# Graph layer with RMS norm, then a top-2 mixture-of-experts feed-forward

A Trainium2 kernel in raw Bass, and a series of changes to it. Each change is traced through the code, then its result is given.

The first half walks `G` groups of 512 tokens: DVE and ACT normalise `xs`, PE aggregates over the adjacency blocks and runs two layers, and Pool raises variances to a power and scatters each token's `payload` row into per-expert regions of `rows`. The second half takes tiles of 128 slots: SP loads each tile into one of `RING` rows of `slot_rows`, DVE normalises it, PE, ACT and DVE run the expert, and Pool writes the result. First-choice tiles go to `forwarded`, and second-choice tiles add to them and go to `out`. All engines run their own streams, and counted semaphores such as `agg_copied`, `agg_r_ready`, `y_ready` and `added[r]` order every hand-over. The scales of `rrms_rows` travel through DRAM in `spread`, a store followed by a broadcast load.

## The inputs

The reference program's inputs, by name, type and shape:

~~~text
x: float32 [128, 64, 128]
adj: float32 [128, 64, 64]
L0_gnn_epsilon: float32 []
L0_gnn_W1: float32 [128, 512]
L0_gnn_b1: float32 [512]
L0_gnn_rms_weight: float32 [512]
L0_gnn_W2: float32 [512, 128]
L0_gnn_b2: float32 [128]
L0_ffn_Wg: float32 [128, 8]
L0_ffn_bg: float32 [8]
L0_ffn_W1: float32 [8, 128, 512]
L0_ffn_b1: float32 [8, 512]
L0_ffn_W2: float32 [8, 512, 128]
L0_ffn_b2: float32 [8, 128]
~~~

## The kernel

This version passes the check below. Parts that the changes do not touch are left out, as marked.

~~~python
from contextlib import ExitStack
import numpy as np
import concourse.bass as bass
from concourse import mybir
F32 = mybir.dt.float32
BF16 = mybir.dt.bfloat16
I32 = mybir.dt.int32
U32 = mybir.dt.uint32
ALU = mybir.AluOpType
ACT = mybir.ActivationFunctionType
AX = mybir.AxisListType
P = 128
JT = 4
GROUP = JT * P
SLOTS = 128
TOP_K = 2
RING = 16
BLOCKS = 4
LN_EPS = 1e-5
RMS_EPS = 1e-6
EARLY_GROUPS = 12
SECOND_GROUPS = 4
STATS_FROM = 5
TOKEN, PLACE, WEIGHT, MEAN, RSTD, X2 = 0, 1, 2, 4, 5, 6
WID = X2 + P
FWD = WID + P
class Chain:
    def __init__(self, engine, sem):
        self.engine, self.sem, self.n = engine, sem, 0
    def link(self, instruction):
        self.n += 1
        instruction.then_inc(self.sem, 1)
        self.engine.wait_ge(self.sem, self.n)
def moe_gnn(nc, x, x_t, adj_t, epsilon, g_w1, g_b1, vectors, g_w2, g_b2, f_wg, f_bg, f_w1, f_w2, f_b2, out):
    T, D = out.shape
    H = g_w1.shape[1]
    E = f_wg.shape[1]
    NODES = 64
    C = H // P
    G = T // GROUP
    KE = TOP_K * E
    ZW = P + E
    PAY = X2 + ZW
    REGION = T + SLOTS
    DUMMY = E * REGION
    TILES = (T + E * (SLOTS - 1)) // SLOTS
    NT = TOP_K * TILES
    EARLY = (EARLY_GROUPS * GROUP - E * (SLOTS - 1)) // SLOTS
    SECONDS = (SECOND_GROUPS * GROUP - E * (SLOTS - 1)) // SLOTS
    BLOCK = 2 * C * P + C + P
    OB1, OB2, OW2 = C * P, C * P + C, C * P + C + P
    NV = vectors.shape[0]
    GRW, GB2, FB1 = 0, C, C + 1
    XT_RING, ADJ_RING = 4, 8
    AHEAD = 4
    assert EARLY >= RING + KE and D == P and C == 4 and G > 8 and SLOTS == P
    with ExitStack() as ctx:
        def sb(name, shape, dt=F32):
            return ctx.enter_context(nc.sbuf_tensor(name, shape, dt))
        def sem(name):
            return ctx.enter_context(nc.semaphore(name))
        rows = [nc.dram_tensor(f"dispatched_rows{k}", (DUMMY + SLOTS, WID), F32).ap() for k in range(TOP_K)]
        forwarded = nc.dram_tensor("forwarded_rows", (DUMMY + SLOTS, FWD), F32).ap()
        rrms_rows = nc.dram_tensor("rrms_rows", (2, GROUP), F32).ap()
# ... lines 65 to 137 left out
        passed = sb("passed", [P, KE])
        skipped = sb("skipped", [P, KE])
        tile_expert = sb("tile_expert", [P, TOP_K])
        tile_row = sb("tile_row", [P, TOP_K])
        over = sb("over", [P, TOP_K])
        early_expert = sb("early_expert", [P, TOP_K], I32)
        early_row = sb("early_row", [P, TOP_K], I32)
        expert_tab = sb("expert_tab", [P, TOP_K], I32)
        row_tab = sb("row_tab", [P, TOP_K], I32)
        slot_rows = sb("slot_rows", [P, RING, FWD])
        slot_n = sb("slot_n", [P, AHEAD + 1, P])
        slot_t = sb("slot_t", [P, 2, SLOTS])
        gelu_t = sb("gelu_t", [P, 2, C, SLOTS])
        y_bias = sb("y_bias", [P, 2, P])
        rrms_all = slot_rows[:, 8:12, :].rearrange("p r w -> p (r w)")[:, 0:GROUP]
        ps = ctx.enter_context(nc.psum_tensor("ps", [P, 8, 512], F32))
        H_BANKS, X2_BANK, AGG_BANK, QR_BANK, SM_BANK = 3, 3, 5, 6, 7
        PR, TO = 64, 192
        SPREAD_FROM = 3
        LAST_GATE, LAST_RANKS, LAST_FIRSTS = 9, 9, 11
        SECONDS_FROM = 3
        TURN_BANK, Y_BANK, FH_BANKS = 5, X2_BANK, 3
        x_loaded = [sem(f"x_loaded{g}") for g in range(G)]
        adj_loaded = [sem(f"adj_loaded{g}") for g in range(G)]
        xt_loaded = [sem(f"xt_loaded{g}") for g in range(G)]
        w1_loaded = sem("w1_loaded")
        b1_loaded = sem("b1_loaded")
        eps_loaded = sem("eps_loaded")
        gate_loaded = sem("gate_loaded")
        w2_loaded = sem("w2_loaded")
        experts_loaded = sem("experts_loaded")
        pool_consts = sem("pool_consts")
        setup_pe = sem("setup_pe")
        setup_act = sem("setup_act")
# ... lines 172 to 192 left out
        rrms_stored = sem("rrms_stored")
        rrms_spread = sem("rrms_spread")
        agg_r_ready = sem("agg_r_ready")
        h_done = sem("h_done")
# ... lines 197 to 217 left out
        tables_ready = sem("tables_ready")
        slots_loaded = [sem(f"slots_loaded{r}") for r in range(RING)]
        slots_normed = sem("slots_normed")
        slots_turned = sem("slots_turned")
        slots_copied = sem("slots_copied")
        block_ready = sem("block_ready")
        fh_done = sem("fh_done")
        gelu_ready = sem("gelu_ready")
        y_done = sem("y_done")
        y_chain = sem("y_chain")
        y_ready = sem("y_ready")
        added = [sem(f"added{r}") for r in range(RING)]
        prior_loaded = [sem(f"prior_loaded{i}") for i in range(SECONDS)]
        def q_bank(g):
            return 2 if g == 1 else QR_BANK
        def live(g):
            return 0 <= g < G
        def after(engine, semaphore, value):
            if value >= 1:
                engine.wait_ge(semaphore, value)
        def cols(g):
            return slice(g * JT, (g + 1) * JT)
        def rstd1_of(g):
            return rstd1[:, cols(g)] if g < STATS_FROM else powers[:, g - STATS_FROM + 1, 2, :]
        def mean_sq_of(g):
            return powers_in[:, g - 1, 0, :] if g else mean_sq0[:]
        def rrms_of(g, j):
            return powers[:, g - 1, 0, j:j + 1] if g else rrms0[:, j:j + 1]
        def expert_of(engine, i):
            if i < EARLY:
                place = early_expert[i:i + 1, 0:1]
            elif i < TILES:
                place = expert_tab[i - EARLY:i - EARLY + 1, 0:1]
            elif i < TILES + SECONDS:
                place = early_expert[i - TILES:i - TILES + 1, 1:2]
            else:
                place = expert_tab[i - TILES - SECONDS:i - TILES - SECONDS + 1, 1:2]
            return engine.value_load(place, min_val=0, max_val=(E - 1) * BLOCK)
        def row_of(engine, i):
            if i < EARLY:
                place = early_row[i:i + 1, 0:1]
            elif i < TILES:
                place = row_tab[i - EARLY:i - EARLY + 1, 0:1]
            elif i < TILES + SECONDS:
                place = early_row[i - TILES:i - TILES + 1, 1:2]
            else:
                place = row_tab[i - TILES - SECONDS:i - TILES - SECONDS + 1, 1:2]
            return engine.value_load(place, min_val=0, max_val=DUMMY)
        block = ctx.enter_context(nc.Block())
        @block.sync
        def _(sp):
            def load_x(g):
                sp.dma_start(xs[:, cols(g), :], x[:, cols(g), :]).then_inc(x_loaded[g], 16)
            def load_adj(g):
                sp.dma_start(adj_in[:, g % ADJ_RING, :, :], adj_t[:, cols(g), :]).then_inc(adj_loaded[g], 16)
            def load_xt(g):
                sp.dma_start(xs_t[:, g % XT_RING, :],
                             x_t[:, g * GROUP:(g + 1) * GROUP]).then_inc(xt_loaded[g], 16)
            load_x(0)
            load_adj(0)
            sp.wait_ge(x_loaded[0], 16)
            for g in range(1, G):
                load_x(g)
                if g < ADJ_RING:
                    load_adj(g)
                if g == 1:
                    sp.dma_start(w2e[:, :, 0:P], g_w2.rearrange("(c p) d -> p c d", p=P)).then_inc(w2_loaded, 16)
                    sp.dma_start(bg_all[:], f_bg.to_broadcast([P, E])).then_inc(w2_loaded, 16)
                if g <= XT_RING:
                    load_xt(g - 1)
            for e in range(E):
# ... lines 289 to 291 left out
                             f_w2[e].rearrange("(c p) d -> p c d", p=P)).then_inc(experts_loaded, 16)
                sp.dma_start(blk[:, OB2:OB2 + P],
                             f_b2[e:e + 1, :].to_broadcast([P, P])).then_inc(experts_loaded, 16)
            def spread(g):
                sp.wait_ge(agg_r_ready, g)
                sp.wait_ge(rrms_raised, g)
                sp.dma_start(rrms_rows[g % 2].rearrange("(p j) -> p j", j=JT),
                             powers[:, g - 1, 0, :]).then_inc(rrms_stored, 16)
                sp.wait_ge(rrms_stored, 16 * (g - SPREAD_FROM + 1))
                sp.dma_start(rrms_all, rrms_rows[g % 2:g % 2 + 1, :].to_broadcast([P, GROUP])).then_inc(rrms_spread, 16)
            for g in range(XT_RING, G):
                if g + XT_RING < G:
                    sp.wait_ge(adj_ready, g + XT_RING - ADJ_RING + 1)
                    load_adj(g + XT_RING)
                sp.wait_ge(l2_done, g - XT_RING + 1)
                load_xt(g)
                if g - 2 >= SPREAD_FROM:
                    spread(g - 2)
            spread(G - 2)
            sp.wait_ge(pool_consts, 5)
            sp.dma_start(rows[0][DUMMY:DUMMY + SLOTS, :], pad_rows[:, 0:WID]).then_inc(padded, 16)
            sp.dma_start(forwarded[DUMMY:DUMMY + SLOTS, :], pad_rows[:]).then_inc(padded, 16)
            def pad(g):
                end = sp.value_load(region_end[0:1, g:g + 1], min_val=0, max_val=DUMMY - SLOTS)
                if g < E:
                    sp.dma_start(rows[0][bass.ds(end, SLOTS), :], pad_rows[:, 0:WID]).then_inc(padded, 16)
                else:
                    sp.dma_start(forwarded[bass.ds(end, SLOTS), :], pad_rows[:]).then_inc(padded, 16)
            def load_slots(i):
                r = i % RING
                if i >= RING:
                    sp.wait_ge(added[r], 16 * (i // RING))
                first = row_of(sp, i)
                if i < TILES + SECONDS:
                    sp.dma_start(slot_rows[:, r, 0:WID],
                                 rows[i // TILES][bass.ds(first, SLOTS), :]).then_inc(slots_loaded[r], 16)
                else:
                    sp.dma_start(slot_rows[:, r, :],
                                 forwarded[bass.ds(first, SLOTS), :]).then_inc(slots_loaded[r], 16)
                return first
            def load_prior(i, first):
                sp.dma_start(slot_rows[:, i % RING, WID:FWD],
                             forwarded[bass.ds(first, SLOTS), WID:FWD]).then_inc(prior_loaded[i - TILES], 16)
            sp.wait_ge(early_table_ready, 1)
            sp.wait_ge(early_dispatched, 16 * JT * EARLY_GROUPS)
            for i in range(RING):
                if i < 4:
                    sp.wait_ge((h_done, h_done, prefix_done, l2_done)[i],
                               (C * (G - 2) + 1, C * (G - 1), G - 2, G - 1)[i])
                elif i < 6:
                    sp.wait_ge(h_done, (C * (G - 1) + 1, C * G)[i - 4])
                else:
                    sp.wait_ge(slots_normed, i - 5)
                load_slots(i)
                if i == 0:
                    spread(G - 1)
            for i in range(RING, EARLY):
                load_slots(i)
                if i == EARLY - 2 * E:
                    sp.wait_ge(ends_ready, 1)
                if i >= EARLY - 2 * E and i % 2 == 0:
                    pad((i - (EARLY - 2 * E)) // 2)
            sp.wait_ge(tables_ready, 1)
            sp.wait_ge(padded, 16 * (E + TOP_K))
            sp.wait_ge(late_dispatched, 16 * JT * (G - EARLY_GROUPS))
# ... lines 357 to 362 left out
            firsts = [load_slots(i) for i in range(TILES, TILES + SECONDS)]
            for i in range(TILES + SECONDS - RING, TILES):
                sp.wait_ge(added[i % RING], 16 * (i // RING + 1))
            for i in range(TILES, TILES + SECONDS, 2):
                load_slots(SECONDS + TILES + (i - TILES) // 2)
                load_prior(i, firsts[i - TILES])
                load_prior(i + 1, firsts[i + 1 - TILES])
            for i in range(TILES + SECONDS + SECONDS // 2, NT):
                load_slots(i)
            for r in range(RING):
                sp.wait_ge(added[r], 16 * len(range(r, NT, RING)))
        @block.gpsimd
        def _(pool):
# ... lines 376 to 390 left out
            def pow_ln1(g):
                pool.wait_ge(var1_ready, g + 1)
                pool.tensor_tensor(rstd1[:, cols(g)], var1[:, cols(g)], neg_half[:, 0:JT],
                                   ALU.pow).then_inc(rstd1_ready, 1)
            def pow_rms0():
                pool.wait_ge(ms_ready, 1)
                pool.tensor_tensor(rrms0[:], mean_sq0[:], neg_half[:, 0:JT], ALU.pow).then_inc(rrms_ready, 1)
            def pow_rms(g):
                pool.wait_ge(ms_ready, g + 1)
                pool.tensor_tensor(powers[:, g - 1, 0, :], powers_in[:, g - 1, 0, :], neg_half[:, 0:JT],
                                   ALU.pow).then_inc(rrms_raised, 1)
            def pow_norms(s):
                last = 3 if live(s + STATS_FROM - 1) else 2
                pool.wait_ge(var2_ready, s)
                if last > 2:
                    pool.wait_ge(var1_ready, s + STATS_FROM)
                pool.tensor_tensor(powers[:, s, 1:last, :], powers_in[:, s, 1:last, :],
                                   neg_half[:, 0:(last - 1) * JT].rearrange("p (a j) -> p a j", j=JT),
                                   ALU.pow).then_inc(powers_ready, 1)
            def dispatch(g, j, k):
                if k == 1:
                    signal = second_dispatched
                else:
                    signal = early_dispatched if g < EARLY_GROUPS else late_dispatched
                pool.wait_ge(rows_ready, g + 1)
                pool.wait_ge(rstd_stored, g + 1)
                pool.indirect_dma_start(
                    rows[k], bass.IndirectOffsetOnAxis(row_idx[:, g, j * TOP_K + k:j * TOP_K + k + 1], 0),
                    payload[:, g * JT + j, 0:WID], None).then_inc(signal, 16)
            def second(n):
                dispatch(n // JT, n % JT, 1)
            def write_tile(i):
                r = i % RING
                pool.wait_ge(y_ready, i + 1)
                if i < TILES:
                    place = bass.IndirectOffsetOnAxis(slot_rows[:, r, PLACE:PLACE + 1].bitcast(I32), 0)
                    pool.indirect_dma_start(forwarded, place, slot_rows[:, r, :], None, bounds_check=DUMMY - 1,
                                            oob_is_err=False).then_inc(added[r], 16)
                else:
                    token = bass.IndirectOffsetOnAxis(slot_rows[:, r, TOKEN:TOKEN + 1].bitcast(I32), 0)
                    pool.indirect_dma_start(out, token, slot_rows[:, r, WID:FWD], None, bounds_check=T - 1,
                                            oob_is_err=False).then_inc(added[r], 16)
            pow_ln1(0)
            pow_ln1(1)
            pool.iota(tile_no[:], [[1, 1]], base=0, channel_multiplier=1,
                      allow_small_or_imprecise_dtypes=True)
            pool.memset(pad_rows[:, TOKEN:PLACE + 1].bitcast(I32), DUMMY)
            pool.iota(payload[:, :, TOKEN].bitcast(I32), [[P, G * JT]], base=0,
                      channel_multiplier=1).then_inc(pool_consts, 1)
            pow_rms0()
            pow_ln1(2)
            pow_rms(1)
            pow_ln1(3)
            pow_ln1(4)
            for s in range(1, G + 1):
                if live(s + 1):
                    pow_rms(s + 1)
                if 0 <= s - SECONDS_FROM < G - SECONDS_FROM:
                    second(s - SECONDS_FROM)
                if s < G:
                    pow_norms(s)
                if live(s - 2):
                    if s == G:
                        pool.wait_ge(fh_done, 6)
                    dispatch(s - 2, 0, 0)
                    if s == G:
                        pow_norms(s)
                        pool.wait_ge(fh_done, 8)
                    elif live(s + 2):
                        pool.wait_ge(q_done, s + 3)
                    else:
                        pool.wait_ge(h_done, C * (s + 1))
                    dispatch(s - 2, 1, 0)
                    if s < G:
                        pool.wait_ge(l2_done, s + 1)
                    else:
                        pool.wait_ge(fh_done, 10)
                    dispatch(s - 2, 2, 0)
                    if s + 1 < G:
                        pool.wait_ge(h_done, C * (s + 1) + 1)
                    else:
                        pool.wait_ge(fh_done, 2 if s < G else 12)
                    dispatch(s - 2, 3, 0)
            for i in range(NT):
                if LAST_FIRSTS <= i < LAST_FIRSTS + JT:
                    dispatch(G - 1, i - LAST_FIRSTS, 0)
                if 0 <= (i - RING) // 4 < SECOND_GROUPS * JT - (G - SECONDS_FROM) and i % 4 == RING % 4:
                    second(G - SECONDS_FROM + (i - RING) // 4)
                write_tile(i)
        @block.tensor
        def _(pe):
            def bank(b, first, width):
                return ps[:, b, first:first + width]
            def busy(count):
                for _ in range(count):
                    pe.matmul(bank(SM_BANK, 0, P), ones[:], ones[:], start=True, stop=True)
            def setup_w1_t():
                pe.wait_ge(setup_dve, 1)
                for c in range(C):
                    mm = pe.transpose(bank(1, c * P, P), w1b[:, c * P:(c + 1) * P], ident[:])
                mm.then_inc(setup_pe, 1)
            def setup_quad():
                pe.wait_ge(setup_act, 1)
                for c in range(C):
                    mm = pe.matmul(bank(2, 0, P), w1b_t[:, c, :], w1b_t[:, c, :],
                                   start=(c == 0), stop=(c == C - 1))
                mm.then_inc(setup_pe, 1)
            def setup_turns():
                pe.wait_ge(gate_loaded, 32)
                pe.matmul(bank(4, 0, E), ones[:], wg[:], start=True, stop=True).then_inc(setup_pe, 1)
                pe.transpose(bank(3, 0, NV), vec_rows[:], ident[0:NV, 0:NV]).then_inc(setup_pe, 1)
            def setup_w2_t():
                pe.wait_ge(w2_loaded, 32)
                pe.wait_ge(setup_dve, 4)
                for c in range(C):
                    mm = pe.transpose(bank(3, c * P, P), w2e[:, c, 0:P], ident[:])
                mm.then_inc(setup_pe, 1)
            def setup_gate():
                pe.wait_ge(setup_act, 3)
                pe.wait_ge(setup_dve, 4)
                for c in range(C):
                    mm = pe.matmul(bank(4, c * E, E), w2_t[:, c, :], ident_wg[:, P:ZW], start=True, stop=True)
                mm.then_inc(setup_pe, 1)
# ... lines 514 to 529 left out
            def sum_squares(g):
                pe.wait_ge(prod_ready, g + 1)
                for j in range(JT):
                    mm = pe.transpose(bank(q_bank(g), j * P, P), prod[:, j * P:(j + 1) * P], ident[:])
                mm.then_inc(ms_done, 1)
            def spread(g):
                if g == 0:
                    pe.wait_ge(rrms_ready, 1)
                else:
                    pe.wait_ge(rrms_raised, g)
                for j in range(JT):
                    mm = pe.transpose(bank(QR_BANK, j * P, P), rrms_of(g, j).to_broadcast([P, P]), ident[:])
                mm.then_inc(spread_done, 1)
# ... lines 543 to 551 left out
            def x2_part(j):
                return bank(X2_BANK + j % 2, j // 2 * ZW, ZW)
            def residual(s, j):
                pe.matmul(x2_part(j), xs_t[:, s % XT_RING, j * P:(j + 1) * P], ident_wg[:],
                          start=True, stop=False)
            def second_layer(s, j):
                for c in range(C):
                    if j == 0:
                        pe.wait_ge(hidden_ready, C * s + c + 1)
                    mm = pe.matmul(x2_part(j), hidden[:, c, j * P:(j + 1) * P], w2e[:, c, :],
                                   start=False, stop=(c == C - 1))
                return mm
            def prefix(g):
# ... lines 565 to 567 left out
                W = JT * KE
# ... lines 569 to 627 left out
            def turn(i):
                pe.wait_ge(slots_normed, i + 1)
                after(pe, slots_copied, i - 1)
                pe.transpose(bank(TURN_BANK + i % 2, 0, P), slot_n[:, i % (AHEAD + 1), :], ident[:]).then_inc(slots_turned, 1)
# ... lines 632 to 667 left out
        def _(act):
            act.dma_start(b1_row, g_b1).then_inc(b1_loaded, 16)
            act.dma_start(w1g, g_w1).then_inc(w1_loaded, 16)
            act.dma_start(eps_col[:], epsilon.to_broadcast([P, 1])).then_inc(eps_loaded, 16)
            act.wait_ge(pool_consts, 2)
            act.activation(table_warm[:], ones[:, 0:1], ACT.Silu)
# ... lines 674 to 678 left out
            def turn_w1():
                act.wait_ge(setup_pe, 2)
                act.copy(spare[:, 3 * H:4 * H], ps[:, 1, :]).then_inc(setup_act, 1)
            def take_quad():
                act.wait_ge(setup_pe, 3)
                act.activation(quad[:], ps[:, 2, 0:P], ACT.Copy, scale=1.0 / H).then_inc(setup_act, 1)
            def turn_w2():
                act.wait_ge(setup_pe, 6)
                act.copy(spare[:, 4 * H:5 * H], ps[:, 3, :]).then_inc(setup_act, 1)
            def silu(s, c):
                act.wait_ge(h_done, C * s + c + 1)
                if c == 0:
                    after(act, l2_done, s)
                act.activation(hidden[:, c, :], ps[:, (C * s + c) % H_BANKS, :], ACT.Silu,
                               scale=vec_cols[:, GRW + c:GRW + c + 1]).then_inc(hidden_ready, 1)
            def bias_xt(g):
                act.wait_ge(xt_loaded[g], 16)
                act.activation(xs_t[:, g % XT_RING, :], xs_t[:, g % XT_RING, :], ACT.Identity,
                               bias=vec_cols[:, GB2:GB2 + 1]).then_inc(xt_biased, 1)
            def take_x2(g):
                act.wait_ge(l2_done, g + 1)
                for h in range(2):
                    act.copy(payload[:, g * JT + h:(g + 1) * JT:2, X2:PAY],
                             ps[:, X2_BANK + h, 0:2 * ZW].rearrange("p (j w) -> p j w", j=2)).then_inc(x2_ready, 1)
            def tanh(g):
                act.wait_ge(gap_ready, g + 1)
                act.wait_ge(powers_ready, g + 1)
                act.copy(payload[:, cols(g), RSTD], powers[:, g + 1, 1, :]).then_inc(rstd_stored, 1)
                act.activation(half_tanh[:, cols(g)], gap[:, cols(g)], ACT.Tanh, scale=0.5).then_inc(tanh_ready, 1)
            def copy_agg(g):
                act.wait_ge(agg_done, g + 1)
                after(act, agg_r_ready, g - 2)
                act.activation(agg[:, g % 3, :], ps[:, AGG_BANK, :], ACT.Identity,
                               bias=ones[:, 0:1]).then_inc(agg_copied, 1)
            def norm1(g):
                act.wait_ge(shift_ready, g + 1)
                after(act, xn_ready, g)
                after(act, agg_done, g - 2)
                for j in range(JT):
                    m = act.activation(xn[:, g % 3, j, :], xs[:, g * JT + j, :], ACT.Identity,
                                       bias=xn_shift[:, g % 2, j:j + 1], scale=rstd1_of(g)[:, j:j + 1])
                m.then_inc(xn_ready, 1)
            norm1(0)
            turn_w1()
            copy_agg(0)
            take_quad()
            norm1(1)
            turn_w2()
            copy_agg(1)
            act.wait_ge(setup_dve, 4)
            bias_xt(0)
            for s in range(G):
                for c in range(C):
                    silu(s, c)
                if s == 0:
                    norm1(2)
                    copy_agg(2)
                elif live(s + 2):
                    copy_agg(s + 2)
                if live(s + 3):
                    norm1(s + 3)
                if live(s + 1):
                    bias_xt(s + 1)
                if s == G - 1:
                    act.activation(table_warm[:], ones[:, 0:1], ACT.Gelu)
                if live(s - 1):
                    tanh(s - 1)
                take_x2(s)
            def copy_slots(i):
                act.wait_ge(slots_turned, i + 1)
                after(act, fh_done, 2 * (i - 1))
                act.copy(slot_t[:, i % 2, :], ps[:, TURN_BANK + i % 2, 0:SLOTS]).then_inc(slots_copied, 1)
            def gelu(i):
                after(act, y_done, i - 1)
                for c in range(C):
                    act.wait_ge(fh_done, 2 * i + c // 2 + 1)
                    act.activation(gelu_t[:, i % 2, c, :],
                                   ps[:, (2 * i + c // 2) % FH_BANKS, c % 2 * SLOTS:(c % 2 + 1) * SLOTS], ACT.Gelu,
                                   bias=block_w[:, i % BLOCKS, OB1 + c:OB1 + c + 1]).then_inc(gelu_ready, 1)
# ... lines 758 to 765 left out
        def _(dve):
# ... lines 767 to 772 left out
            def stats1_of(g):
                dve.wait_ge(x_loaded[g], 16)
                for j in range(JT):
                    m = dve.bn_stats(stats1[:, j, :], xs[:, g * JT + j, :])
                ln1.link(m)
                for j in range(JT):
                    m = dve.bn_aggr(mv1[:, g * JT + j, :], stats1[:, j, :])
                ln1.link(m)
                var = var1[:, cols(g)] if g < STATS_FROM else powers_in[:, g - STATS_FROM + 1, 2, :]
                dve.tensor_scalar(var, mv1[:, cols(g), 1], LN_EPS, None, ALU.add).then_inc(var1_ready, 1)
            def norm1(g):
                if g < STATS_FROM:
                    dve.wait_ge(rstd1_ready, g + 1)
                else:
                    dve.wait_ge(powers_ready, g - STATS_FROM + 1)
                after(dve, xn_ready, g - 1)
                dve.scalar_tensor_tensor(xn_shift[:, g % 2, :], mv1[:, cols(g), 0], -1.0, rstd1_of(g),
                                         ALU.mult, ALU.mult).then_inc(shift_ready, 1)
            def place_adj(g):
                dve.wait_ge(adj_loaded[g], 16)
                after(dve, agg_done, g - 3)
                for h in range(P // NODES):
                    half = slice(h * NODES, (h + 1) * NODES)
                    m = dve.tensor_tensor(
                        adj_blocks[half, g % 4, :, half], adj_in[half, g % ADJ_RING, :, :],
                        eps_ident[half, half].rearrange("p (a n) -> p a n", a=1).to_broadcast([NODES, JT, NODES]),
                        ALU.add)
                m.then_inc(adj_ready, 1)
            def product(g):
                dve.wait_ge(q_done, g + 1)
                after(dve, ms_done, g)
                dve.tensor_tensor(prod[:], agg[:, g % 3, :], ps[:, q_bank(g), :], ALU.mult).then_inc(prod_ready, 1)
            def mean_square(g):
                dve.wait_ge(ms_done, g + 1)
                squares.link(dve.tensor_reduce(sum_sq[:], ps[:, q_bank(g), :].rearrange("p (j d) -> p j d", j=JT),
                                               AX.X, ALU.add))
                dve.tensor_scalar(mean_sq_of(g), sum_sq[:], RMS_EPS, RMS_EPS,
                                  ALU.add, ALU.max).then_inc(ms_ready, 1)
            def scale_agg(g):
                after(dve, h_done, C * (g - 1))
                if g < SPREAD_FROM:
                    dve.wait_ge(spread_done, g + 1)
                    dve.tensor_tensor(agg_r[:, g % 2, :], agg[:, g % 3, :], ps[:, QR_BANK, :],
                                      ALU.mult).then_inc(agg_r_ready, 1)
                else:
                    dve.wait_ge(rrms_spread, 16 * (g - SPREAD_FROM + 1))
                    dve.tensor_tensor(agg_r[:, g % 2, :].rearrange("p (j q) -> p j q", j=JT),
                                      agg[:, g % 3, :].rearrange("p (j q) -> p j q", j=JT),
                                      rrms_all.rearrange("p (q j) -> p j q", j=JT),
                                      ALU.mult).then_inc(agg_r_ready, 1)
            def stats2_of(g):
                dve.wait_ge(x2_ready, 2 * (g + 1))
                for j in range(JT):
                    m = dve.bn_stats(stats2[:, j, :], payload[:, g * JT + j, X2:X2 + P])
                ln2.link(m)
            def moments2_of(g):
                mine = payload[:, cols(g), :]
                for j in range(JT):
                    m = dve.bn_aggr(payload[:, g * JT + j, MEAN:RSTD + 1], stats2[:, j, :])
# ... lines 832 to 834 left out
            def gate_scores(g):
                dve.wait_ge(powers_ready, g + 1)
                rstd2 = powers[:, g + 1, 1, :].rearrange("p (j a) -> p j a", a=1)
                gate.link(dve.tensor_tensor(scaled[:], payload[:, cols(g), X2 + P:PAY],
                                            rstd2.to_broadcast([P, JT, E]), ALU.mult))
                gate.link(dve.tensor_tensor(logits[:], scaled[:],
                                            bg_all[:].rearrange("p (a e) -> p a e", a=1).to_broadcast([P, JT, E]),
                                            ALU.add))
            def gate_top(g):
                for j in range(JT):
                    m = dve.max(top_vals[:, j, :], logits[:, j, :])
                gate.link(m)
            def gate_index(g):
                for j in range(JT):
                    m = dve.max_index(top_idx[:, j, :], top_vals[:, j, :], logits[:, j, :])
                gate.link(m)
            def gate_choice(g):
                dve.tensor_tensor(gap[:, cols(g)], top_vals[:, :, 0], top_vals[:, :, 1],
                                  ALU.subtract).then_inc(gap_ready, 1)
                gate.link(dve.tensor_copy(top_no[:], top_idx[:, :, 0:TOP_K]))
# ... lines 855 to 862 left out
            def rank_rows(g):
                dve.wait_ge(prefix_done, g + 1)
                ranks.link(dve.tensor_tensor(
                    row_cand[:], ps[:, SM_BANK, PR:PR + JT * KE].rearrange("p (j g) -> p j g", j=JT),
                    next_row[:].rearrange("p (a g) -> p a g", a=1).to_broadcast([P, JT, KE]), ALU.add))
                dve.tensor_tensor(next_row[:], next_row[:], ps[:, SM_BANK, TO:TO + KE],
                                  ALU.add).then_inc(prefix_used, 1)
                ranks.link(dve.tensor_tensor(
                    row_cand[:], row_cand[:], chosen[:, g % 2, :].rearrange("p (j g) -> p j g", j=JT), ALU.mult))
            def place_rows(g):
                ranks.link(dve.tensor_reduce(
                    row_f[:], row_cand[:].rearrange("p j (k e) -> p (j k) e", k=TOP_K), AX.X, ALU.add))
                dve.wait_ge(tanh_ready, g + 1)
                for k in range(TOP_K):
                    dve.tensor_scalar(payload[:, cols(g), WEIGHT + k], half_tanh[:, cols(g)], 0.5 - k, 0.5,
                                      ALU.mult, ALU.add)
                dve.tensor_copy(payload[:, cols(g), PLACE].bitcast(I32),
                                row_f[:].rearrange("p (j k) -> p j k", k=TOP_K)[:, :, 1])
                dve.tensor_copy(row_idx[:, g, :], row_f[:]).then_inc(rows_ready, 1)
            def setup_w1():
                dve.wait_ge(setup_pe, 1)
                setup.link(dve.scalar_tensor_tensor(w1b[:], ps[:, 0, :], 1.0 / D, w1g, ALU.mult, ALU.add))
# ... lines 885 to 899 left out
            def setup_w2():
                dve.wait_ge(w2_loaded, 32)
                dve.wait_ge(setup_pe, 7)
                setup.link(dve.tensor_copy(w2e[:, :, P:ZW], ps[:, 4, 0:C * E].rearrange("p (c e) -> p c e", c=C)))
            tables = Chain(dve, table_chain)
            def early_counts(k):
                ks = slice(k * E, (k + 1) * E)
                tables.link(dve.tensor_copy(early_next[:, ks], next_row[:, ks]))
# ... lines 908 to 923 left out
            def by_choice(table):
                return table[:].rearrange("p (k e) -> p k e", k=TOP_K)
# ... lines 926 to 946 left out
            def ends():
                tables.link(dve.tensor_copy(region_end[:], next_row[:]))
                dve.tensor_tensor(tiles_f[:], next_row[:], region_base[:], ALU.subtract).then_inc(ends_ready, 1)
# ... lines 950 to 956 left out
            def last_tables_2():
                dve.tensor_scalar(skip[:], tiles_f[:], -float(SLOTS), float(REGION), ALU.mult, ALU.add)
                for k in range(TOP_K):
                    ks = slice(k * E, (k + 1) * E)
                    m = dve.tensor_tensor_scan(tiles_cum[:, ks], tiles_f[:, ks], zeros_e[:], 0.0, ALU.add, ALU.add)
                tables.link(m)
            def last_tables_3():
                dve.scalar_tensor_tensor(skip[:], taken_step[:], float(SLOTS), skip[:], ALU.mult, ALU.add)
                tables.link(dve.tensor_scalar(passed[:], tiles_cum[:], tile_no[:, 0:1], None, ALU.is_le))
                dve.tensor_reduce(tile_expert[:], passed[:].rearrange("p (k e) -> p k e", k=TOP_K), AX.X, ALU.add)
            def last_tables_4():
                tables.link(dve.tensor_tensor(skipped[:], passed[:], skip[:], ALU.mult))
                tables.link(dve.tensor_reduce(tile_row[:], skipped[:].rearrange("p (k e) -> p k e", k=TOP_K),
                                              AX.X, ALU.add))
                dve.tensor_scalar(over[:], tile_expert[:], float(E), float(DUMMY), ALU.is_ge, ALU.mult)
            def last_tables_5():
                tables.link(dve.tensor_tensor(tile_row[:], tile_row[:], first_row[:], ALU.add))
                tables.link(dve.tensor_tensor(tile_row[:], tile_row[:], over[:], ALU.add))
                tables.link(dve.tensor_scalar(expert_tab[:], tile_expert[:], float(E - 1), float(BLOCK),
                                              ALU.min, ALU.mult))
                dve.tensor_scalar(row_tab[:], tile_row[:], float(DUMMY), None, ALU.min).then_inc(tables_ready, 1)
            def copy_block(i, at):
                after(dve, y_done, i - BLOCKS + 1)
                dve.tensor_copy(block_w[:, i % BLOCKS, :], experts[:, bass.ds(at, OW2)]).then_inc(block_ready, 1)
            def norm_slots(i):
                dve.wait_ge(slots_loaded[i % RING], 16 * (i // RING + 1))
                after(dve, slots_turned, i - AHEAD)
                row = slot_rows[:, i % RING, :]
                dve.tensor_scalar(slot_n[:, i % (AHEAD + 1), :], row[:, X2:WID], row[:, MEAN:MEAN + 1], row[:, RSTD:RSTD + 1],
                                  ALU.subtract, ALU.mult).then_inc(slots_normed, 1)
# ... lines 987 to 997 left out
            product(0)
            mean_square(0)
            setup_rows()
            stats1_of(2)
# ... lines 1002 to 1004 left out
            setup_w2()
            mean_square(1)
            place_adj(2)
            stats1_of(3)
            place_adj(3)
            norm1(3)
            scale_agg(1)
            stats1_of(4)
            place_adj(4)
            product(2)
            stats1_of(5)
            for s in range(1, G):
                if live(s + 1):
                    mean_square(s + 1)
                if live(s + 4):
                    place_adj(s + 4)
                if live(s - 1):
                    stats2_of(s - 1)
                    moments2_of(s - 1)
                if live(s + 3):
                    norm1(s + 3)
                if live(s + STATS_FROM):
                    stats1_of(s + STATS_FROM)
                if s == EARLY_GROUPS + 1:
                    early_counts(0)
                    early_table_1()
                if s == G - 1:
                    norm_slots(0)
                    norm_slots(1)
                if live(s - 1):
                    gate_scores(s - 1)
                    gate_top(s - 1)
                if s + 1 < SPREAD_FROM:
                    scale_agg(s + 1)
                if live(s - 1):
                    gate_index(s - 1)
                    gate_choice(s - 1)
                if s == EARLY_GROUPS + 1:
                    early_table_2()
                if live(s + 2):
                    product(s + 2)
                if live(s + 1) and s + 1 >= SPREAD_FROM:
                    scale_agg(s + 1)
                if s == G - 2:
                    first_at = expert_of(dve, 0)
                    second_at = expert_of(dve, 1)
                    third_at = expert_of(dve, 2)
                    copy_block(0, first_at)
                if s == G - 1:
                    copy_block(1, second_at)
                    norm_slots(2)
                    norm_slots(3)
                    copy_block(2, third_at)
                if live(s - 1):
                    rank_rows(s - 1)
                    place_rows(s - 1)
                if s == SECOND_GROUPS:
                    dve.wait_ge(prefix_used, SECOND_GROUPS)
                    early_counts(1)
            def finish(i):
                r = i % RING
                dve.wait_ge(y_done, i + 1)
                dve.tensor_tensor(y_bias[:, i % 2, :], ps[:, Y_BANK + i % 2, 0:P],
                                  block_w[:, i % BLOCKS, OB2:OB2 + P], ALU.add).then_inc(y_chain, 1)
                dve.wait_ge(y_chain, i + 1)
                row = slot_rows[:, r, :]
                dve.scalar_tensor_tensor(row[:, WID:FWD], y_bias[:, i % 2, :], row[:, WEIGHT:WEIGHT + 1],
                                         row[:, X2:WID], ALU.mult, ALU.add).then_inc(y_ready, 1)
            def take_second(i):
                dve.wait_ge(y_done, i + 1)
                dve.tensor_tensor(slot_rows[:, i % RING, X2:WID], ps[:, Y_BANK + i % 2, 0:P],
                                  block_w[:, i % BLOCKS, OB2:OB2 + P], ALU.add).then_inc(y_chain, 1)
            def close_second(i):
                row = slot_rows[:, i % RING, :]
                dve.wait_ge(y_chain, i + 1)
                if i < TILES + SECONDS:
                    dve.wait_ge(prior_loaded[i - TILES], 16)
                dve.scalar_tensor_tensor(row[:, WID:FWD], row[:, X2:WID], row[:, WEIGHT + 1:WEIGHT + 2],
                                         row[:, WID:FWD], ALU.mult, ALU.add).then_inc(y_ready, 1)
            at = expert_of(dve, 3)
            for i in range(NT):
# ... lines 1086 to 1134 left out
_IN = ["x", "x_t", "adj_t", "epsilon", "g_w1", "g_b1", "vectors", "g_w2", "g_b2", "f_wg", "f_bg", "f_w1", "f_w2",
       "f_b2"]
def kernel(x, adj, L0_gnn_epsilon, L0_gnn_W1, L0_gnn_b1, L0_gnn_rms_weight, L0_gnn_W2, L0_gnn_b2,
# ... lines 1138 to 1140 left out
    B, N, D = x.shape
    E = L0_ffn_Wg.shape[1]
# ... lines 1143 to 1161 left out
    for name in _IN:
        a = np.ascontiguousarray(given[name])
        arrays[f"in_{name}"] = a
        args.append(nc.dram_tensor(f"in_{name}", a.shape, mybir.dt.from_np(a.dtype), kind="ExternalInput").ap())
    out = nc.dram_tensor("out_y", (B * N, D), F32, kind="ExternalOutput").ap()
# ... lines 1167 to 1170 left out
~~~

## The check

Each version is built for the chip and then run in the instruction-level simulator with its race detector on. The run must end, and the outputs must be finite and agree with the reference within bounds. A version can fail by a data race (a PSUM bank conflict among them), a semaphore race, a deadlock, NaN or inf, wrong values, a read of memory that it has not written, or a refusal by the build. The simulator fills memory that was never written with NaN and refuses most reads of bytes that still belong to an earlier tile.

## Change 1, to the kernel above

This one passes the check and is taken as given; a later change starts from it.

~~~diff
--- before.py
+++ after.py
@@ -20,6 +20,7 @@
 RMS_EPS = 1e-6
 EARLY_GROUPS = 12
 SECOND_GROUPS = 4
+PAUSE = 320
 STATS_FROM = 5
 TOKEN, PLACE, WEIGHT, MEAN, RSTD, X2 = 0, 1, 2, 4, 5, 6
 WID = X2 + P
@@ -144,12 +145,13 @@
         early_row = sb("early_row", [P, TOP_K], I32)
         expert_tab = sb("expert_tab", [P, TOP_K], I32)
         row_tab = sb("row_tab", [P, TOP_K], I32)
-        slot_rows = sb("slot_rows", [P, RING, FWD])
+        slot_rows = xs[:].rearrange("p t d -> p (t d)")[:, 0:RING * FWD].rearrange("p (r w) -> p r w", r=RING)
+        pause_row = sb("pause_row", [1, PAUSE])
         slot_n = sb("slot_n", [P, AHEAD + 1, P])
         slot_t = sb("slot_t", [P, 2, SLOTS])
         gelu_t = sb("gelu_t", [P, 2, C, SLOTS])
         y_bias = sb("y_bias", [P, 2, P])
-        rrms_all = slot_rows[:, 8:12, :].rearrange("p r w -> p (r w)")[:, 0:GROUP]
+        rrms_all = sb("rrms_all", [P, GROUP])
         ps = ctx.enter_context(nc.psum_tensor("ps", [P, 8, 512], F32))
         H_BANKS, X2_BANK, AGG_BANK, QR_BANK, SM_BANK = 3, 3, 5, 6, 7
         PR, TO = 64, 192
@@ -158,8 +160,8 @@
         SECONDS_FROM = 3
         TURN_BANK, Y_BANK, FH_BANKS = 5, X2_BANK, 3
         x_loaded = [sem(f"x_loaded{g}") for g in range(G)]
-        adj_loaded = [sem(f"adj_loaded{g}") for g in range(G)]
-        xt_loaded = [sem(f"xt_loaded{g}") for g in range(G)]
+        adj_loaded = [sem(f"adj_loaded{r}") for r in range(ADJ_RING)]
+        xt_loaded = [sem(f"xt_loaded{r}") for r in range(XT_RING)]
         w1_loaded = sem("w1_loaded")
         b1_loaded = sem("b1_loaded")
         eps_loaded = sem("eps_loaded")
@@ -226,6 +228,7 @@
         y_done = sem("y_done")
         y_chain = sem("y_chain")
         y_ready = sem("y_ready")
+        paused = sem("paused")
         added = [sem(f"added{r}") for r in range(RING)]
         prior_loaded = [sem(f"prior_loaded{i}") for i in range(SECONDS)]
         def q_bank(g):
@@ -269,10 +272,10 @@
             def load_x(g):
                 sp.dma_start(xs[:, cols(g), :], x[:, cols(g), :]).then_inc(x_loaded[g], 16)
             def load_adj(g):
-                sp.dma_start(adj_in[:, g % ADJ_RING, :, :], adj_t[:, cols(g), :]).then_inc(adj_loaded[g], 16)
+                sp.dma_start(adj_in[:, g % ADJ_RING, :, :], adj_t[:, cols(g), :]).then_inc(adj_loaded[g % ADJ_RING], 16)
             def load_xt(g):
                 sp.dma_start(xs_t[:, g % XT_RING, :],
-                             x_t[:, g * GROUP:(g + 1) * GROUP]).then_inc(xt_loaded[g], 16)
+                             x_t[:, g * GROUP:(g + 1) * GROUP]).then_inc(xt_loaded[g % XT_RING], 16)
             load_x(0)
             load_adj(0)
             sp.wait_ge(x_loaded[0], 16)
@@ -298,7 +301,7 @@
                 sp.dma_start(rrms_rows[g % 2].rearrange("(p j) -> p j", j=JT),
                              powers[:, g - 1, 0, :]).then_inc(rrms_stored, 16)
                 sp.wait_ge(rrms_stored, 16 * (g - SPREAD_FROM + 1))
-                sp.dma_start(rrms_all, rrms_rows[g % 2:g % 2 + 1, :].to_broadcast([P, GROUP])).then_inc(rrms_spread, 16)
+                sp.dma_start(rrms_all[:], rrms_rows[g % 2:g % 2 + 1, :].to_broadcast([P, GROUP])).then_inc(rrms_spread, 16)
             for g in range(XT_RING, G):
                 if g + XT_RING < G:
                     sp.wait_ge(adj_ready, g + XT_RING - ADJ_RING + 1)
@@ -419,6 +422,9 @@
                     payload[:, g * JT + j, 0:WID], None).then_inc(signal, 16)
             def second(n):
                 dispatch(n // JT, n % JT, 1)
+            def pause(i):
+                after(pool, paused, i)
+                pool.memset(pause_row[:], 0.0).then_inc(paused, 1)
             def write_tile(i):
                 r = i % RING
                 pool.wait_ge(y_ready, i + 1)
@@ -477,6 +483,7 @@
                 if 0 <= (i - RING) // 4 < SECOND_GROUPS * JT - (G - SECONDS_FROM) and i % 4 == RING % 4:
                     second(G - SECONDS_FROM + (i - RING) // 4)
                 write_tile(i)
+                pause(i)
         @block.tensor
         def _(pe):
             def bank(b, first, width):
@@ -692,7 +699,7 @@
                 act.activation(hidden[:, c, :], ps[:, (C * s + c) % H_BANKS, :], ACT.Silu,
                                scale=vec_cols[:, GRW + c:GRW + c + 1]).then_inc(hidden_ready, 1)
             def bias_xt(g):
-                act.wait_ge(xt_loaded[g], 16)
+                act.wait_ge(xt_loaded[g % XT_RING], 16 * (g // XT_RING + 1))
                 act.activation(xs_t[:, g % XT_RING, :], xs_t[:, g % XT_RING, :], ACT.Identity,
                                bias=vec_cols[:, GB2:GB2 + 1]).then_inc(xt_biased, 1)
             def take_x2(g):
@@ -789,7 +796,7 @@
                 dve.scalar_tensor_tensor(xn_shift[:, g % 2, :], mv1[:, cols(g), 0], -1.0, rstd1_of(g),
                                          ALU.mult, ALU.mult).then_inc(shift_ready, 1)
             def place_adj(g):
-                dve.wait_ge(adj_loaded[g], 16)
+                dve.wait_ge(adj_loaded[g % ADJ_RING], 16 * (g // ADJ_RING + 1))
                 after(dve, agg_done, g - 3)
                 for h in range(P // NODES):
                     half = slice(h * NODES, (h + 1) * NODES)
@@ -818,7 +825,7 @@
                     dve.wait_ge(rrms_spread, 16 * (g - SPREAD_FROM + 1))
                     dve.tensor_tensor(agg_r[:, g % 2, :].rearrange("p (j q) -> p j q", j=JT),
                                       agg[:, g % 3, :].rearrange("p (j q) -> p j q", j=JT),
-                                      rrms_all.rearrange("p (q j) -> p j q", j=JT),
+                                      rrms_all[:].rearrange("p (q j) -> p j q", j=JT),
                                       ALU.mult).then_inc(agg_r_ready, 1)
             def stats2_of(g):
                 dve.wait_ge(x2_ready, 2 * (g + 1))
~~~

## Change 2, on top of change 1

~~~diff
--- before.py
+++ after.py
@@ -14,7 +14,7 @@
 GROUP = JT * P
 SLOTS = 128
 TOP_K = 2
-RING = 16
+RING = 24
 BLOCKS = 4
 LN_EPS = 1e-5
 RMS_EPS = 1e-6
@@ -228,7 +228,6 @@
         y_done = sem("y_done")
         y_chain = sem("y_chain")
         y_ready = sem("y_ready")
-        paused = sem("paused")
         added = [sem(f"added{r}") for r in range(RING)]
         prior_loaded = [sem(f"prior_loaded{i}") for i in range(SECONDS)]
         def q_bank(g):
@@ -422,9 +421,8 @@
                     payload[:, g * JT + j, 0:WID], None).then_inc(signal, 16)
             def second(n):
                 dispatch(n // JT, n % JT, 1)
-            def pause(i):
-                after(pool, paused, i)
-                pool.memset(pause_row[:], 0.0).then_inc(paused, 1)
+            def pause():
+                pool.memset(pause_row[:], 0.0)
             def write_tile(i):
                 r = i % RING
                 pool.wait_ge(y_ready, i + 1)
@@ -483,7 +481,6 @@
                 if 0 <= (i - RING) // 4 < SECOND_GROUPS * JT - (G - SECONDS_FROM) and i % 4 == RING % 4:
                     second(G - SECONDS_FROM + (i - RING) // 4)
                 write_tile(i)
-                pause(i)
         @block.tensor
         def _(pe):
             def bank(b, first, width):
~~~

The change raises `RING` from 16 to 24, removes the `paused` semaphore and the `pause` calls, and leaves an uncalled `pause`. Two things are to be checked: whether the 24-row `slot_rows` view stays inside `xs` and covers only columns whose reads are ordered before `load_slots`, and whether the `RING`-based `added` waits and `second` dispatches still order each slot's reuse and the `forwarded` reads.

The view is now 24 * 262 = 6288 floats and ends in group 12. The early table is built at `s == EARLY_GROUPS + 1`, 13, inside `range(1, G)`, so `G` is at least 14 and `xs` at least 7168 wide. ACT's `norm1(13)` waits for `xn_ready` 13, so group 12 has been read; `tanh(11)` follows it, and `rstd_stored` 12, `dispatch(11, j, 0)` and the 768 of `early_dispatched` carry that to SP before `load_slots(0)`.

Tile i reuses its slot after `added[r]` reaches 16 * (i // 24), one 16 for every earlier tile there. The loads up to `TILES + SECONDS - 1` cover the writes through `TILES + SECONDS - 25`, and `range(TILES + SECONDS - RING, TILES)` waits for the rest before any read of `forwarded`. Loads 6 to 23 wait for `slots_normed` i - 5, which concerns tiles already loaded. `EARLY` = 48 - E must reach 24 + 2E, which eight experts meet exactly. At most five `second` calls remain, at i = 24 to 40, behind no tile later than 39. `pause` has no caller, so nothing writes `pause_row`.

Verdict: it passes the check.

Result: the version passed the check.

## Change 3, to the kernel above

This one passes the check and is taken as given; later changes start from it.

~~~diff
--- before.py
+++ after.py
@@ -332,6 +332,7 @@
             def load_prior(i, first):
                 sp.dma_start(slot_rows[:, i % RING, WID:FWD],
                              forwarded[bass.ds(first, SLOTS), WID:FWD]).then_inc(prior_loaded[i - TILES], 16)
+            spread(G - 1)
             sp.wait_ge(early_table_ready, 1)
             sp.wait_ge(early_dispatched, 16 * JT * EARLY_GROUPS)
             for i in range(RING):
@@ -343,8 +344,6 @@
                 else:
                     sp.wait_ge(slots_normed, i - 5)
                 load_slots(i)
-                if i == 0:
-                    spread(G - 1)
             for i in range(RING, EARLY):
                 load_slots(i)
                 if i == EARLY - 2 * E:
@@ -1014,8 +1013,8 @@
             product(2)
             stats1_of(5)
             for s in range(1, G):
-                if live(s + 1):
-                    mean_square(s + 1)
+                if s == 1:
+                    mean_square(2)
                 if live(s + 4):
                     place_adj(s + 4)
                 if live(s - 1):
@@ -1057,6 +1056,9 @@
                     copy_block(2, third_at)
                 if live(s - 1):
                     rank_rows(s - 1)
+                if live(s + 2):
+                    mean_square(s + 2)
+                if live(s - 1):
                     place_rows(s - 1)
                 if s == SECOND_GROUPS:
                     dve.wait_ge(prefix_used, SECOND_GROUPS)
~~~

## Change 4, on top of change 3

~~~diff
--- before.py
+++ after.py
@@ -344,6 +344,8 @@
                 else:
                     sp.wait_ge(slots_normed, i - 5)
                 load_slots(i)
+                if i == 0:
+                    spread(G - 1)
             for i in range(RING, EARLY):
                 load_slots(i)
                 if i == EARLY - 2 * E:
@@ -442,12 +444,14 @@
             pow_ln1(3)
             pow_ln1(4)
             for s in range(1, G + 1):
-                if live(s + 1):
-                    pow_rms(s + 1)
+                if s == 1:
+                    pow_rms(2)
                 if 0 <= s - SECONDS_FROM < G - SECONDS_FROM:
                     second(s - SECONDS_FROM)
                 if s < G:
                     pow_norms(s)
+                if s == 1:
+                    pow_rms(3)
                 if live(s - 2):
                     if s == G:
                         pool.wait_ge(fh_done, 6)
@@ -465,6 +469,8 @@
                     else:
                         pool.wait_ge(fh_done, 10)
                     dispatch(s - 2, 2, 0)
+                    if live(s + 2):
+                        pow_rms(s + 2)
                     if s + 1 < G:
                         pool.wait_ge(h_done, C * (s + 1) + 1)
                     else:
~~~

The change adds a `spread(G - 1)` call after `load_slots(0)`, keeping the one before the loop, and moves the `pow_rms` calls earlier on Pool. Two things are to be checked: whether every `rrms_rows` store and `rrms_all` load is ordered by the `rrms_stored` and `rrms_spread` counts, and whether `ms_ready` can reach each `pow_rms` threshold without work that Pool issues later.

SP now runs `spread(G - 1)` twice. The first call stores row (G - 1) % 2 of `rrms_rows`, and its load from that row lifts `rrms_spread` to 16 * (G - 3). SP never waits for `rrms_spread`; DVE does, in `scale_agg(G - 1)` of iteration G - 2. Before the second call SP passes `early_table_ready`, from iteration 13, before that step because `expert_of(dve, 0)` reads the table there; `early_dispatched`, for groups 0 to 11; and `h_done` C * (G - 2) + 1. That last count belongs to group G - 2, whose `scale_agg` waited for 16 * (G - 4). In the kernel above all three waits stand ahead of the only `spread(G - 1)`, for which `scale_agg(G - 1)` waits, so none of them can rest on that step. The second call's own waits are already met. Its store overwrites the row while the first load may still read it.

`pow_rms(s + 2)` needs `mean_square(s + 2)` in DVE iteration s; the `powers_ready` s and `pow_rms(s + 1)` ahead of that are issued earlier on Pool, so this place holds.

A second fault is that the repeated load finds `rrms_stored` already at its threshold and no wait orders its landing in slots 8 and 9 against the read in `scale_agg(G - 1)`. The store is issued before it, so the race on `rrms_rows` comes first.

Verdict: it fails with a data race.

Result: the version failed with a data race.

~~~text
RaceCondition: Single-core race (core 0)
WRITE(rrms_rows) without proper synchronization with prior op READ(rrms_rows) that updates rrms_spread to 208, but this WRITE only waited on rrms_spread >= 192. Both are SDMA packets (numbered per (queue, engine) ring, over the whole run, in the order their producers registered them): prior is packets on HWDGE queue of SP (qSPDynamicHW) engines 0,1,2,3,4,5,6,7,8,9,10,11,12,13,14,15 (#101 on engine 0); current is packets on HWDGE queue of SP (qSPDynamicHW) engines 0,1,2,3,4,5,6,7,8,9,10,11,12,13,14,15 (#103 on engine 0): the two DMAs spray these bytes over their engines differently (or the simu [cut]
[cut]
~~~

## Change 5, on top of change 3

~~~diff
--- before.py
+++ after.py
@@ -743,6 +743,8 @@
                 if live(s - 1):
                     tanh(s - 1)
                 take_x2(s)
+                if live(s + 3):
+                    copy_agg(s + 3)
             def copy_slots(i):
                 act.wait_ge(slots_turned, i + 1)
                 after(act, fh_done, 2 * (i - 1))
~~~

The change adds a `copy_agg(s + 3)` call after `take_x2(s)` and keeps the existing `copy_agg(s + 2)` call in each iteration. Two things are to be checked: whether each `agg_copied` count stands for the completed copying of one further group out of `AGG_BANK`, and whether every write to `agg[:, g % 3, :]` is ordered against the reads in `product` and `scale_agg`.

ACT now calls `copy_agg` for groups 0 and 1, then 2 and 3 at s = 0, 3 and 4 at s = 1, 4 and 5 at s = 2. Each call adds one to `agg_copied`. Count 4 comes with the first copy of group 3 and count 5 with its second copy, although 5 is group 4's count in the version it starts from. The counts no longer stand for one further group each.

Group 3 lives in `agg[:, 0, :]`. `product(3)` reads it in DVE iteration 1 after `q_done` 4, and `scale_agg(3)` in iteration 2. The second `copy_agg(3)` writes that slot after `silu(1, 3)`, waiting only for `agg_done` 4 and `agg_r_ready` 1, which is `scale_agg(0)`. In the version it starts from, the only copy of group 3 stood there behind the same ACT waits, so none of them can rest on a read of that copy.

Count 4 now arrives with the first copy. The reads of slot 0 leading to `q_done` 4 and in `product(3)` are left unordered with the second write, a race on `agg`.

Verdict: it fails with a data race.

Result: the version failed with a data race.

~~~text
RaceCondition: Single-core race (core 0)
READ(agg) without proper synchronization with prior op WRITE(agg) which is Activation instruction #43, but this READ is only synchronized with Activation instructions through #42.
Prior Instruction I-12240 : ACT Activation wait:S[agg_r_ready]>=1 out=[dt.float32@agg_set:[[1536, 128], [1, 512]]] in=[dt.float32@ps_set+2560:[[4096, 128], [1, 512]], dt.float32@ones_set:[[128, 128], [1, 1]], 1, 0] func=ActivationFunctionType.Identity  update:S[agg_copied]++1
Current Instruction I-3945 :  PE Matmult wait:S[agg_r_ready]>=3 out=[dt.float32@ps_set+3072:[[4096, 128], [1, 512]]] in=[dt.float32@agg_set:[[1536, 128], [1, 512]], dt.float32@quad_set:[[128, 128], [1, 128]]] start_tensor_calc=True stop_tensor_calc=True tile_size=(128, 128) tile_position=(0, 0)  update:S[q_done]++1
~~~
